# A change to a kernel

A Trainium2 kernel in raw Bass. Each change is traced through the code before it is run; then its result is given, and at the end why.

## The inputs

From the reference program:

~~~python
kernel_name = 'mk_decoder_preln_d4_seqx_r8_a0a6e4'
~~~

The reference program's inputs, by name, type and shape:

~~~text
x: float32 [16, 128, 128]
ctx_1024: float32 [16, 128, 128]
fside_SxS2_0: float32 [128, 128]
L0_attn_W_attn: float32 [128, 384]
L0_attn_W_proj: float32 [128, 128]
L0_xattn_ifgate_w: float32 [16, 384]
L0_xattn_ifgate_b: float32 [16]
L0_xattn_outnorm_w: float32 [128]
L0_ffn_w_gate: float32 [128, 8]
L0_ffn_w_noise: float32 [128, 8]
L0_ffn_Wd: float32 [8, 128, 64]
L0_ffn_bd: float32 [8, 64]
L0_ffn_Wu: float32 [8, 64, 128]
L0_ffn_bu: float32 [8, 128]
L1_attn_rotation_params: float32 [16, 8]
L1_attn_entangle_params: float32 [16, 8]
L1_xattn_ln_g: float32 [128]
L1_xattn_ln_b: float32 [128]
L1_xattn_cln_g: float32 [128]
L1_xattn_cln_b: float32 [128]
L1_xattn_Wq: float32 [128, 1024]
L1_xattn_Wkv: float32 [128, 128]
L1_xattn_Wo: float32 [1024, 128]
L1_xattn_Wff1: float32 [128, 1024]
L1_xattn_Wff2: float32 [512, 128]
L1_ffn_W1: float32 [512, 128]
L1_ffn_b1: float32 [512]
L1_ffn_W2: float32 [128, 512]
L1_ffn_b2: float32 [128]
L1_ffn_scale: float32 []
L2_attn_W_in: float32 [128, 512]
L2_attn_conv_w: float32 [256, 1, 4]
L2_attn_conv_b: float32 [256]
L2_attn_W_x: float32 [256, 96]
L2_attn_W_dt: float32 [64, 256]
L2_attn_b_dt: float32 [256]
L2_attn_A_log: float32 [256, 16]
L2_attn_D_param: float32 [256]
L2_attn_W_out: float32 [256, 128]
L2_xattn_W_q: float32 [128, 1024]
L2_xattn_W_k: float32 [128, 1024]
L2_xattn_W_v: float32 [128, 1024]
L2_xattn_W_out: float32 [1024, 128]
L2_xattn_b_out: float32 [128]
L2_ffn_w_gate: float32 [352, 128]
L2_ffn_w_up: float32 [352, 128]
L2_ffn_w_down: float32 [128, 352]
L3_attn_Wq: float32 [128, 512]
L3_attn_bq: float32 [512]
L3_attn_Wk: float32 [128, 512]
L3_attn_bk: float32 [512]
L3_attn_Wv: float32 [128, 512]
L3_attn_bv: float32 [512]
L3_attn_Wo: float32 [512, 128]
L3_attn_bo: float32 [128]
L3_attn_alpha: float32 [8, 64]
L3_attn_aug_param: float32 [1, 8, 64]
L3_attn_ln_scale: float32 [128]
L3_attn_ln_bias: float32 [128]
L3_xattn_w: float32 [1, 1, 128]
L3_xattn_u: float32 [1, 1, 128]
L3_ffn_gate_w: float32 [14, 128]
L3_ffn_w1: float32 [14, 128, 256]
L3_ffn_b1: float32 [14, 256]
L3_ffn_w2: float32 [14, 256, 128]
L3_ffn_b2: float32 [14, 128]
~~~

## The kernel

This version passes the check below. Parts that the changes do not touch are left out, as marked.

~~~python
from contextlib import ExitStack
import numpy as np
import concourse.bass as bass
from concourse import mybir
from concourse.alu_op_type import AluOpType as ALU
F32 = mybir.dt.float32
BF16 = mybir.dt.bfloat16
U32 = mybir.dt.uint32
I32 = mybir.dt.int32
ACT = mybir.ActivationFunctionType
AX = mybir.AxisListType
P = 128
NB = 16
D = 128
QUAD = 4
NQ = NB // QUAD
TOK = NB * P
QT = QUAD * P
FP4 = 16
FP4_LINKS = 8
NEG = -1.0e30
# ... lines 22 to 28 stand in the diff
    "l1_xattn": dict(ln_g=(128, 1), ln_b=(128, 1), cln_g=(128, 1), cln_b=(128, 1), wq=(128, 1024), wkk=(128, 128),
                     wv=(128, 64), wo=(128, 1024), wff1=(128, 1024), wff2=(128, 512)),
    "l1_ffn": dict(w1=(128, 512), b1=(128, 4), w2=(128, 512), b2=(1, 128), scale=(128, 1)),
    "l2_mamba": dict(w_in=(128, 512), conv_w=(128, 8), conv_b=(128, 2), w_x=(128, 256), w_bc=(128, 192), w_dt=(128, 256),
                     b_dt=(128, 2), a_log=(128, 32), d_skip=(128, 2), w_out=(128, 256)),
    "l2_xattn": dict(wq=(128, 1024), wk=(128, 1024), wv=(128, 1024), wo=(128, 1024), b_out=(1, 128), bias=(128, 128)),
    "l2_ffn": dict(wg=(128, 384), wu=(128, 384), wd=(128, 352)),
    "l3_attn": dict(wq=(128, 512), wk=(128, 512), wv=(128, 512), bq=(128, 4), bk=(128, 4), bv=(128, 4),
                    wo=(128, 512), bo=(1, 128), alpha=(128, 4), aug=(128, 4), ln_scale=(128, 128),
                    ln_bias=(128, 128), heads=(128, 32)),
    "l3_rwkv": dict(w=(128, 1), u=(128, 1)),
    "l3_moe": dict(gate=(128, 14), w1=(128, 3584), b1=(128, 28), w2=(128, 3584), b2=(14, 128)),
}
EARLY = ("l0_attn", "l0_mlstm", "l0_moe", "l1_attn", "l1_xattn", "l1_ffn")
def spans(group):
    at, out = 0, {}
    for name, (rows, cols) in LAYOUT[group].items():
# ... lines 46 to 49 left out
    _, lo, hi = spans(group)[0][name]
# ... lines 51 to 53 left out
def after(eng, sem, value):
    if whole(value) and value <= 0:
        return
    eng.wait_ge(sem, value)
def heads4(ap):
    return ap.rearrange("p (h k) -> p h k", h=4)
def along(ap, shape):
    return ap.unsqueeze(len(ap.shape)).broadcast_to(shape)
# ... lines 62 to 68 left out
class Scope:
    def __init__(self, nc, G, tag):
        self.nc, self.G, self.tag, self.stack, self.sems = nc, G, tag, ExitStack(), []
# ... lines 72 to 77 left out
    def sb(self, name, shape, dt=F32):
        return self.stack.enter_context(self.nc.sbuf_tensor(f"{self.tag}_{name}", shape, dt))
    def sem(self, name):
        handle = self.nc.alloc_semaphore(f"{self.tag}_{name}")
        self.sems.append(handle)
        return handle
    def block(self):
        return self.stack.enter_context(self.nc.Block())
# ... lines 86 to 93 left out
class Link:
    def __init__(self, eng, sem, base=0):
        self.eng, self.sem, self.base, self.n = eng, sem, base, 0
    def __call__(self, ins):
        self.n += 1
        ins.then_inc(self.sem, 1)
        self.eng.wait_ge(self.sem, self.base + self.n)
    def note(self, ins):
        self.n += 1
        ins.then_inc(self.sem, 1)
    def catch(self):
        self.eng.wait_ge(self.sem, self.base + self.n)
def row_stats(nc, s, src, eps, twice=False):
# ... lines 107 to 116 left out
    def stats_of(dve, half):
# ... lines 118 to 122 left out
        both, apart, spread, apart2 = (small[:, n, bs] for n in range(4))
# ... lines 124 to 150 left out
def layernorm(nc, G, tag, weights, src=None, outT=None, eps=1e-5, gT=None, bT=None, also=None, also_act=None,
# ... lines 152 to 154 left out
    first, G.started = not G.started, True
    spent, G.spent = G.spent, []
    for handle in G.cleared:
        nc.release_semaphore(handle)
    G.cleared = []
    with Scope(nc, G, f"ln_{tag}") as s:
        mean, rs, rstd, stats_of, rstd_of = row_stats(nc, s, src, eps, twice)
        normed, turned, stored = (s.sem(n) for n in ("normed", "turned", "stored"))
        block = s.block()
        @block.sync
        def _(sp):
            if fetch:
                for group in EARLY:
                    sp.wait_ge(G.loaded[group], 16)
                sp.dma_start(G.pack[fetch], G.aps[fetch]).then_inc(G.loaded[fetch], 16)
            clear_spent(nc, G, sp, spent)
            for group in (weights, *more) if weights else ():
                sp.wait_ge(G.loaded[group], 16)
# ... lines 173 to 192 left out
        def _(pool):
            for half in range(2):
                rstd_of(pool, half)
            if also_pool:
                also_pool(pool)
        @block.tensor
        def _(pe):
            if first:
                pe.wait_ge(G.loaded["const"], 16)
            for q in range(NQ):
                pe.wait_ge(normed, QUAD * (q + 1))
                for j in range(QUAD):
                    mm = nc.tensor.transpose(G.ps[:, q, j * P:(j + 1) * P], G.xn[:, q * QUAD + j, :], G.c["ident"])
                mm.then_inc(turned, 1)
        @block.scalar
        def _(act):
            if also_act:
                also_act(act)
            if weights and gT is not None:
                act.wait_ge(G.loaded[weights], 16)
            for q in range(NQ):
                act.wait_ge(turned, q + 1)
                dst, bank = outT[:, q * QUAD:(q + 1) * QUAD, :], heads4(G.ps[:, q, :])
                if gT is None:
                    nc.scalar.copy(dst, bank).then_inc(stored, 1)
                else:
                    nc.scalar.activation(dst, bank, ACT.Identity, bias=bT, scale=gT).then_inc(stored, 1)
class Heads:
    def __init__(self, tag, dv, narrow, v_cols, kvT, proj, end, reader, w, q_cols=P, k_cols=P, scale=None, q_scale=None,
                 b_out=None, mask=None, bias=None, on_keys=None):
        self.tag, self.dv, self.narrow = tag, dv, narrow
        self.q_cols, self.k_cols, self.v_cols, self.kvT = q_cols, k_cols, v_cols, kvT
        self.proj, self.end, self.reader, self.w = proj, end, reader, w
        self.scale, self.q_scale, self.b_out = scale, q_scale, b_out
        self.mask, self.bias, self.on_keys = mask, bias, on_keys
# ... lines 228 to 230 left out
    dv, narrow = cfg.dv, cfg.narrow
# ... lines 232 to 235 left out
        q_sb = s.sb("q", [P, 2, cfg.q_cols])
        k_sb = s.sb("k", [P, 2, cfg.k_cols])
        v_sb = s.sb("v", [P, 2, cfg.v_cols]) if cfg.v_cols else None
        src = s.sb("src", [P, 2, P])
        k_one = s.sb("k_one", [P, 2, 512]) if narrow else None
        biased = s.sb("biased", [P, 2, 512]) if cfg.bias else None
        probs = s.sb("probs", [P, 2, 512])
        probsT = s.sb("probsT", [P, 2, 512])
        neg_max = s.sb("neg_max", [P, 2, 4])
        row_sum = s.sb("row_sum", [P, 2, 16])
        recip = s.sb("recip", [P, 16])
# ... lines 247 to 251 left out
            oT = s.sb("oT", [P, 1, P])[:]
# ... lines 253 to 278 left out
        block = s.block()
# ... lines 280 to 299 left out
            def turn(u, hg):
                after(pe, exped, u + 1)
                after(pe, copied, u + 1 - len(T))
                for g in range(4):
                    mm = nc.tensor.transpose(of(T, hg)[:, g * P:(g + 1) * P],
                                             probs[:, hg % 2, g * P:(g + 1) * P], G.c["ident"])
                mm.then_inc(turned, 1)
# ... lines 307 to 410 left out
                copy = nc.scalar.copy if me == "A" else nc.vector.tensor_copy
# ... lines 412 to 415 left out
            copy = nc.scalar.copy if me == "A" else nc.vector.tensor_copy
# ... lines 417 to 536 left out
    def __init__(self, tag, kvT, w, proj, own_keys, b_out=None, bias=None):
        self.tag, self.kvT, self.w, self.proj, self.own_keys, self.b_out, self.bias = tag, kvT, w, proj, own_keys, b_out, bias
# ... lines 539 to 541 left out
def wide_attention(nc, G, cfg):
    U, DV = 4, 64
    T_LAG, V_LAG = 3, 4
    STEPS = NB * U
    SCALE = DV ** -0.5
    chunks = 8 if cfg.own_keys else 1
    n_proj = len(cfg.proj)
    with Scope(nc, G, cfg.tag) as s:
        q_sb = s.sb("q", [P, 2, 8, P])
        k_sb = s.sb("k", [P, 2, chunks, 2 * P])
        v_sb = s.sb("v", [P, 2, 1024 if cfg.own_keys else DV])
        biased = s.sb("biased", [P, 2, 512]) if cfg.bias else None
        probs = s.sb("probs", [P, 4, 4, P])
        probsT = s.sb("probsT", [P, 2, 4, P])
        neg_max = s.sb("neg_max", [P, 2, 4])
        row_sum = s.sb("row_sum", [P, 4, 4])
        recip = s.sb("recip", [P, 2, 4])
        oT = s.sb("oT", [P, 2, 8, P])
# ... lines 560 to 563 left out
        S_BANK, T_BANK, P_BANK, O_BANK, OUT_BANK = (0, 1), 2, (3, 6), (4, 5), 7
        names = [name for name, *_ in cfg.proj]
        N_Q, N_K, N_V = 2, sum(n[0] == "k" for n in names), sum(n[0] in "v" or n == "kv" for n in names)
        block = s.block()
# ... lines 568 to 581 left out
        def _(pe):
# ... lines 583 to 598 left out
            def scores(t):
# ... lines 600 to 612 left out
            def turn(t):
                pe.wait_ge(normed, t + 1)
                after(pe, copied, t)
                for g in range(4):
                    mm = nc.tensor.transpose(G.ps[:, T_BANK, g * P:(g + 1) * P], probs[:, t % 4, g, :], G.c["ident"])
                mm.then_inc(turned, 1)
            def times_v(t):
# ... lines 620 to 626 left out
                if cfg.own_keys:
                    for g in range(4):
                        rows, h = slice(DV * (g % 2), DV * (g % 2) + DV), wide_head(u, g)
# ... lines 630 to 636 left out
            def finish(b):
                pe.wait_ge(o_copied, 2 * (b + 1))
                after(pe, added, b)
                for c in range(8):
                    mm = nc.tensor.matmul(G.ps[:, OUT_BANK, 0:P], oT[:, b % 2, c, :], cfg.w["o"][:, c * P:(c + 1) * P],
                                          start=c == 0, stop=c == 7 and cfg.b_out is None)
                if cfg.b_out is not None:
                    mm = nc.tensor.matmul(G.ps[:, OUT_BANK, 0:P], G.c["ones_row"], cfg.b_out, start=False, stop=True)
                mm.then_inc(out_made, 1)
# ... lines 646 to 659 left out
        def take(eng, me, n, name, b):
# ... lines 661 to 663 left out
            copy = nc.scalar.copy if me == "A" else nc.vector.tensor_copy
# ... lines 665 to 670 left out
            if name == "kv":
                copy(k_sb[0:DV, b % 2, 0, 0:P], bank[0:DV, 0:P])
                copy(k_sb[DV:P, b % 2, 0, P:2 * P], bank[DV:P, 0:P]).then_inc(k_set, 1)
                copy(v_sb[:, b % 2, :], bank[:, P:P + DV]).then_inc(v_set, 1)
            elif name[0] == "v":
                c0 = 512 * int(name[1])
                copy(v_sb[:, b % 2, c0:c0 + 512], bank).then_inc(v_set, 1)
            elif name[0] == "q":
                c0 = 4 * int(name[1])
                nc.scalar.activation(q_sb[:, b % 2, c0:c0 + 4, :], heads4(bank), ACT.Copy, scale=SCALE).then_inc(q_set, 1)
            else:
                c0 = 4 * int(name[1])
                copy(k_sb[0:DV, b % 2, c0:c0 + 4, 0:P], heads4(bank[0:DV, :]))
                copy(k_sb[DV:P, b % 2, c0:c0 + 4, P:2 * P], heads4(bank[DV:P, :])).then_inc(k_set, 1)
        def take_o(eng, me, t):
            b, u = t // U, t % U
            half = u // 2
            eng.wait_ge(summed, t + 1)
            if b > 1:
                eng.wait_ge(out_made, b - 1)
            copy = nc.scalar.copy if me == "A" else nc.vector.tensor_copy
            copy(oT[:, b % 2, 4 * half:4 * half + 4, :], heads4(G.ps[:, O_BANK[half], :])).then_inc(o_copied, 1)
        @block.scalar
        def _(act):
            for n, name in enumerate(names):
                take(act, "A", n, name, 0)
            for t in range(STEPS + V_LAG + 1):
                if t < STEPS:
                    act.wait_ge(maxed, t + 1)
                    after(act, turned, t - 3)
                    values = biased[:, t % 2, :] if cfg.bias else G.ps[:, S_BANK[t % 2], :]
                    for g in range(4):
                        ins = nc.scalar.activation(probs[:, t % 4, g, :], values[:, g * P:(g + 1) * P], ACT.Exp,
                                                   bias=neg_max[:, t % 2, g:g + 1], accum_out=row_sum[:, t % 4, g:g + 1])
                    ins.then_inc(exped, 1)
# ... lines 706 to 711 left out
        def _(dve):
            nc.vector.memset(k_sb[:], 0.0).then_inc(padded, 1)
# ... lines 714 to 716 left out
            for t in range(STEPS + V_LAG + 2):
                if t < STEPS:
                    dve.wait_ge(scored, t + 1)
                    after(dve, exped, t - 1)
                    values = G.ps[:, S_BANK[t % 2], :]
                    if cfg.bias:
                        nc.vector.tensor_tensor(biased[:, t % 2, :], values, cfg.bias(t % U), ALU.add).then_inc(bias_added, 1)
                        dve.wait_ge(bias_added, t + 1)
                        values = biased[:, t % 2, :]
                    nc.vector.tensor_reduce(neg_max[:, t % 2, :], heads4(values), AX.X, ALU.max, negate=True).then_inc(maxed, 1)
                    for n, name, b in at_step(t):
                        take(dve, "V", n, name, b)
                if T_LAG <= t < STEPS + T_LAG:
                    v = t - T_LAG
                    dve.wait_ge(turned, v + 1)
                    after(dve, summed, v - 1)
                    nc.vector.tensor_copy(probsT[:, v % 2, :, :], heads4(G.ps[:, T_BANK, :])).then_inc(copied, 1)
                if 1 <= t < STEPS + 1:
                    v = t - 1
                    dve.wait_ge(exped, v + 1)
                    after(dve, normed, v - 1)
                    nc.vector.reciprocal(recip[:, v % 2, :], row_sum[:, v % 4, :]).then_inc(inverted, 1)
                v = t - V_LAG
                if not cfg.own_keys and 0 <= v < STEPS and v % 2 == 1:
                    take_o(dve, "V", v)
                if t >= V_LAG + U and (t - V_LAG - U) % U == 1:
                    b = (t - V_LAG - U) // U
                    dve.wait_ge(out_made, b + 1)
                    nc.vector.tensor_tensor(G.x[:, b, :], G.x[:, b, :], G.ps[:, OUT_BANK, 0:P], ALU.add).then_inc(added, 1)
        @block.gpsimd
        def _(pool):
            for t in range(STEPS):
# ... lines 749 to 761 stand in the diff
        q_scale = s.sb("q_scale", [P, 1])
        own = s.sem("own")
# ... lines 764 to 771 stand in the diff
        self.ew = s.sb("ew", [P, 1])
        self.keep = s.sb("keep", [P, QUAD, 2 + P])
        self.ek = s.sb("ek", [P, NB, 2 + P])
        self.ekv = s.sb("ekv", [P, NB, 2 + P])
        self.cur = s.sb("cur", [P, NB, P])
        self.cur_v = s.sb("cur_v", [P, NB, P])
        self.scans = [s.sb(f"scan{n}", [P, QUAD, 2 + P]) for n in range(4)]
        self.num = s.sb("num", [P, QUAD, P])
        self.den = s.sb("den", [P, QUAD, P])
        self.zeroed, self.exped, self.own, self.own_set, self.summed, self.den_set, self.num_set, self.inverted, self.used = (
            s.sem("wkv_" + n) for n in (
                "zeroed", "exped", "own", "own_set", "summed", "den_set", "num_set", "inverted", "used"))
    def exponentials(self, act):
        nc, G = self.nc, self.G
# ... lines 786 to 789 left out
        nc.scalar.activation(self.cur[:], G.ctxT[:], ACT.Exp, bias=self.w["u"]).then_inc(self.exped, 1)
    def earlier_values(self, pool):
        nc, G = self.nc, self.G
        for rows in (self.ek, self.ekv):
            nc.gpsimd.memset(rows[:, :, 0:1], 0.0)
            nc.gpsimd.memset(rows[:, :, 1 + P:2 + P], 0.0)
        pool.wait_ge(self.exped, 1)
# ... lines 797 to 799 left out
    def decay(self, pool):
# ... lines 801 to 806 left out
    def scan(self, dve, q):
# ... lines 808 to 816 left out
        for out, n in ((self.num, 0), (self.den, 1)):
            ins = nc.vector.tensor_tensor(out[:], scans[n][:, :, 0:P], scans[n + 2][:, :, 2:2 + P], ALU.add)
        ins.then_inc(self.summed, 1)
    def add_own(self, pool, q):
        nc, quad = self.nc, slice(q * QUAD, (q + 1) * QUAD)
        pool.wait_ge(self.summed, q + 1)
# ... lines 823 to 825 left out
    def invert(self, dve, q, j):
        dve.wait_ge(self.den_set, q + 1)
        self.nc.vector.reciprocal(self.den[:, j, :], self.den[:, j, :]).then_inc(self.inverted, 1)
    def divide(self, pool, q):
        pool.wait_ge(self.num_set, q + 1)
        pool.wait_ge(self.inverted, QUAD * (q + 1))
# ... lines 832 to 847 left out
def swiglu(nc, G, w, wkv):
    CH = 4
    with Scope(nc, G, "swiglu") as s:
        gate = s.sb("gate", [P, 2, QT])
        hidden = s.sb("hidden", [P, CH, QT])
        made, gated, multiplied, out_made, added = (s.sem(n) for n in ("made", "gated", "multiplied", "out_made", "added"))
        block = s.block()
# ... lines 855 to 879 left out
        def _(act):
            with act.Fori(0, NQ) as q:
                for c in range(CH):
                    act.wait_ge(made, CH * q + c + 1)
                    if c < 2:
                        act.wait_ge(multiplied, CH * q)
                    else:
                        act.wait_ge(multiplied, CH * q + c - 1)
                    nc.scalar.activation(gate[:, c % 2, :], G.ps[:, 2 * (c % 2), :], ACT.Silu).then_inc(gated, 1)
# ... lines 889 to 906 left out
        def _(pool):
            wkv.own_values(pool)
            for q in range(NQ):
                wkv.add_own(pool, q)
                wkv.divide(pool, q)
def l1_ffn(nc, G):
    w = G.w["l1_ffn"]
    K = 32
    layernorm(nc, G, "l1_ffn", "l1_ffn")
    with Scope(nc, G, "l1_ffn") as s:
# ... lines 917 to 923 left out
        zeroed, padded, shifted, staged, low1, low2, w1_set, w2_set, h_made, gelued, out_made, added = (
# ... lines 925 to 930 left out
        block = s.block()
        @block.sync
        def _(sp):
            sp.dma_start(moved[1:K, :, :], G.xn[0:K - 1, :, :]).then_inc(shifted, 16)
# ... lines 935 to 991 left out
                    nc.vector.scalar_tensor_tensor(w1[:, slot, :], G.ps[:, 0, :], w["scale"], w["w1"], ALU.mult,
                                                   ALU.add).then_inc(w1_set, 1)
                    dve.wait_ge(low2, b + 1)
                    after(dve, out_made, b - 1)
                    nc.vector.scalar_tensor_tensor(w2[:, slot, :], G.ps[:, 1, :], w["scale"], w["w2"], ALU.mult,
                                                   ALU.add).then_inc(w2_set, 1)
# ... lines 998 to 1008 left out
        def _(act):
            def body(i, k):
                b, slot = 2 * i + k, k % 2
                if whole(b) and b >= NB:
                    return
                act.wait_ge(h_made, b + 1)
                after(act, out_made, b - 1)
                for c in range(4):
                    ins = nc.scalar.activation(hT[:, slot, c * P:(c + 1) * P], G.ps[:, 2 + slot, c * P:(c + 1) * P],
                                               ACT.Gelu, bias=w["b1"][:, c:c + 1])
                ins.then_inc(gelued, 1)
            bodies(act, body)
# ... lines 1021 to 1023 left out
        bias = s.sb("bias", [P, 16, P])
# ... lines 1025 to 1027 left out
                nc.vector.tensor_scalar(bias[:, i, :], w["bias"], 2.0 ** -(wide_head(i // 4, i % 4) + 1), None, ALU.mult)\
# ... lines 1029 to 1059 left out
    E, CH = 8, 4
# ... lines 1061 to 1067 left out
        total = s.sb("total", [P, NB])
# ... lines 1069 to 1074 left out
         added) = (s.sem(n) for n in ("scored", "own", "padded", "shifted", "exped", "gates_set", "turned", "gatesT_set",
                                      "staged", "made", "relued", "multiplied", "out_made", "added"))
        block = s.block()
# ... lines 1078 to 1084 left out
                mm = nc.tensor.transpose(G.ps[0:E, 4 + b // 4, (b % 4) * P:(b % 4 + 1) * P], gates[:, b, :], G.c["ident"])
# ... lines 1086 to 1152 left out
        def _(pool):
            nc.gpsimd.memset(gatesT[:], 0.0).then_inc(padded, 1)
            nc.gpsimd.memset(gatesT_q[:], 0.0).then_inc(padded, 1)
            pool.wait_ge(gatesT_set, 1)
            with pool.Fori(0, NQ // 2) as i:
                for k in range(2):
                    q = 2 * i + k
                    pool.wait_ge(out_made, 2 * i)
                    nc.gpsimd.tensor_copy(gatesT_q[0:E, k, :].rearrange("p (b t) -> p b t", b=QUAD),
                                          gatesT[0:E, bass.ds(q * QUAD, QUAD), :]).then_inc(staged, 1)
def l0_mlstm(nc, G):
    w = G.w["l0_mlstm"]
    H, DH, CAP, EPS = 8, 16, 15.0, 5e-5
    W = DH + 1
# ... lines 1167 to 1169 left out
    with Scope(nc, G, "l0_mlstm") as s:
# ... lines 1171 to 1173 left out
        zeros = s.sb("zeros", [P, P])
# ... lines 1175 to 1186 left out
        decay = s.sb("decay", [P, 2, H, P])
# ... lines 1188 to 1197 left out
        E_BANK, S_BANK, O_BANK = (0, 1), (2, 3, 4, 5), (6, 7)
        block = s.block()
# ... lines 1200 to 1243 left out
            nc.tensor.transpose(G.ps[:, 6, 0:P], floor_row[:], G.c["ident"]).then_inc(cols_turned, 1)
# ... lines 1245 to 1323 left out
            nc.vector.tensor_scalar(bias15[:], w["bias"], 1.0 / CAP, None, ALU.mult)
# ... lines 1325 to 1328 left out
                link.note(nc.vector.tensor_scalar(minus[:, n, :], G.c["ident"][0:R3, 0:R3], -1.0, None, ALU.mult))
            link.catch()
            nc.vector.tensor_copy(thrice[:], G.c["ident"].rearrange("p (q k) -> p q k", q=NQ).unsqueeze(2)
                                  .broadcast_to([P, NQ, 3, 32])).then_inc(minus_set, 1)
# ... lines 1333 to 1347 left out
            def normalize(pair):
                dve.wait_ge(summed, 2 * (pair + 1))
                after(dve, added, pair - 1)
                sums = G.ps[:, O_BANK[pair % 2], 0:2 * H * W].rearrange("p (b h w) -> p b h w", b=2, w=W)
                link(nc.vector.tensor_reduce(den[:], sums[:, :, :, DH:W], AX.X, ALU.max, apply_absolute_value=True))
                link(nc.vector.scalar_tensor_tensor(den[:], den[:], EPS, floor_col[:, 2 * pair:2 * pair + 2, :], ALU.add, ALU.max))
                link(nc.vector.reciprocal(den[:], den[:]))
                nc.vector.tensor_tensor(hid[:, pair % 2, :, :, :], sums[:, :, :, 0:DH], along(den[:], [P, 2, H, DH]), ALU.mult)\
                  .then_inc(o_read, 1)
# ... lines 1357 to 1395 left out
def l2_mamba(nc, G):
    w = G.w["l2_mamba"]
    NS, TAPS = 16, 4
    M = 2 * NS
# ... lines 1400 to 1407 left out
    with Scope(nc, G, "l2_mamba") as s:
# ... lines 1409 to 1439 left out
        B_BANK, C_BANK, DA_BANK, SUM_BANK, X_BANK = 0, 1, (2, 3), (4, 5), (6, 7)
        XD_BANK, DT_BANK, OUT_BANK, BC_BANK = 6, 6, 6, 7
        block = s.block()
        bank4 = lambda n: heads4(G.ps[:, n, :])
        flat = lambda a: a.rearrange("p b t -> p (b t)")
        at = lambda t: (t // NS, t % NS)
# ... lines 1446 to 1509 left out
                nc.tensor.matmul(G.ps[:, SUM_BANK[half], :], G.c["ident"], hc[:, t % 4, half, :], start=False,
                                 stop=n == NS - 1).then_inc((sum0, sum1)[half], 1)
# ... lines 1512 to 1726 left out
            def add(q):
                dve.wait_ge(out_made, q + 1)
                x = G.x[:, q * QUAD:(q + 1) * QUAD, :]
                nc.vector.tensor_tensor(x, x, bank4(OUT_BANK), ALU.add).then_inc(added, 1)
            for half in range(2):
                nc.vector.tensor_scalar(skip[:, half, :], G.c["ident"], w["d_skip"][:, half:half + 1], None, ALU.mult)
# ... lines 1733 to 1750 left out
                link.note(nc.vector.tensor_scalar(minus[:, n, :], G.c["ident"][0:3 * M, 0:3 * M], -1.0, None, ALU.mult))
# ... lines 1752 to 1822 left out
    scale, inverse = (m[:, 0:n] for m in small)
    blocks = lambda a: a.rearrange("p (n k) -> p n k", k=FP4)
    link(v.tensor_reduce(scale, src, AX.X, ALU.max, apply_absolute_value=True))
# ... lines 1826 to 1853 left out
        block = s.block()
# ... lines 1855 to 1901 left out
                    mm = nc.tensor.transpose(G.ps[:, 0, j * P:(j + 1) * P], xq[:, j, :], G.c["ident"])
# ... lines 1903 to 1914 left out
                def turn(j):
                    pe.wait_ge(h_copied, QUAD * q + max(j - 1, 0))
                    for c, (lo, rows) in enumerate(CH):
                        mm = nc.tensor.transpose(G.ps[0:rows, (5, 7)[j % 2], c * P:(c + 1) * P], hid[:, j, lo:lo + rows],
                                                 G.c["ident"])
                    mm.then_inc(h_turned, 1)
# ... lines 1921 to 1968 left out
def l3_attn(nc, G):
    w = G.w["l3_attn"]
    H, DH, CH = 8, 64, 4
    layernorm(nc, G, "l3_attn", "l3_attn")
    with Scope(nc, G, "l3_attn") as s:
        decay = s.sb("decay", [P, CH])
# ... lines 1975 to 1977 left out
        q_sb = s.sb("q", [P, CH, QT])
        qk = s.sb("qk", [P, CH, QT])
# ... lines 1980 to 2000 left out
        Q_BANK, K_BANK, S_BANK, T_BANK, V_BANK, P_BANK, O_BANK = (0, 1), (2, 3), 4, 5, (6, 4), (7, 5), 3
# ... lines 2002 to 2013 left out
            def project(q, js):
                pe.wait_ge(o_set, CH * (q + 1))
                after(pe, out_copied, q)
                for j in js:
                    for c in range(CH):
                        nc.tensor.matmul(G.ps[:, O_BANK, j * P:(j + 1) * P], o[:, c, j * P:(j + 1) * P],
                                         w["wo"][:, c * D:(c + 1) * D], start=c == 0, stop=False)
                    mm = nc.tensor.matmul(G.ps[:, O_BANK, j * P:(j + 1) * P], G.c["ones_row"], w["bo"], start=False, stop=True)
                if QUAD - 1 in js:
                    mm.then_inc(out_made, 1)
# ... lines 2024 to 2138 left out
            def add(link, q):
                dve.wait_ge(rstd, q + 1)
                for j in range(QUAD):
                    link.note(nc.vector.tensor_scalar(out[:, j, :], out[:, j, :], mean[:, j:j + 1], rs[:, j:j + 1],
                                                      ALU.subtract, ALU.mult))
                link.catch()
                link(nc.vector.tensor_tensor(out[:], out[:], w["ln_scale"].unsqueeze(1).broadcast_to([P, QUAD, D]), ALU.mult))
                link(nc.vector.tensor_tensor(out[:], out[:], w["ln_bias"].unsqueeze(1).broadcast_to([P, QUAD, D]), ALU.add))
                x = G.x[:, bass.ds(q * QUAD, QUAD), :]
                nc.vector.tensor_tensor(x, x, out[:], ALU.add).then_inc(added, 1)
# ... lines 2149 to 2192 left out
        def _(pool):
            nc.gpsimd.memset(neg_half[:], -0.5).then_inc(exponent, 1)
            pool.wait_ge(exponent, 1)
            with pool.Fori(0, NQ) as q:
                pool.wait_ge(var_ready, q + 1)
                nc.gpsimd.tensor_tensor(rs, ve, neg_half[:], ALU.pow).then_inc(rstd, 1)
# ... lines 2199 to 2223 left out
        def _(pool):
            for half in range(2):
                rstd_of(pool, half)
        @block.tensor
        def _(pe):
            for q in range(NQ):
                for j in range(QUAD):
                    mm = nc.tensor.transpose(G.ps[:, q, j * P:(j + 1) * P], G.wkv[:, q * QUAD + j, :], G.c["ident"])
                mm.then_inc(turned, 1)
        @block.scalar
        def _(act):
            for b in range(NB):
                if b % HALF == 0:
                    act.wait_ge(shifted, 1 + b // HALF)
                nc.scalar.activation(r[:, b, :], G.x[:, b, :], ACT.Sigmoid, bias=shift[:, b:b + 1], scale=rs[:, b:b + 1])\
                  .then_inc(r_set, 1)
def l3_moe(nc, G):
# ... lines 2241 to 2243 left out
    with Scope(nc, G, "l3_moe") as s:
# ... lines 2245 to 2306 left out
        def _(pool):
            pool.wait_ge(gatesT_set, 1)
            with pool.Fori(0, NQ) as q:
                pool.wait_ge(bias_made, q)
                nc.gpsimd.tensor_copy(gates_one[:], gatesT[:, bass.ds(q * QUAD, QUAD), :]).then_inc(gated_copied, 1)
        @block.scalar
        def _(act):
# ... lines 2314 to 2318 left out
            with act.Fori(0, NQ) as q:
                for e in range(E):
                    act.wait_ge(h_made, E * q + e + 1)
                    act.wait_ge(y_made, E * q + max(e - 1, 0))
                    for c in range(CH):
                        ins = nc.scalar.activation(hidden[:, e % 2, c, :], G.ps[:, 2 * (e % 2) + c, :], ACT.Gelu,
                                                   bias=w["b1"][:, e * CH + c:e * CH + c + 1])
# ... lines 2326 to 2365 left out
    def _(sp):
        half = NB // 2
        for n in range(2):
            sp.dma_start(G.x[:, n * half:(n + 1) * half, :], aps["x"][:, n * half:(n + 1) * half, :])\
              .then_inc(G.loaded[f"x{n}"], 16)
        for group in LAYOUT:
            if group == "l3_moe":
                continue
            sp.dma_start(G.pack[group], aps[group]).then_inc(G.loaded[group], 16)
            if group == "l0_attn":
                sp.dma_start(G.ctxT[:], aps["ctxT"]).then_inc(G.loaded["ctxT"], 16)
                sp.dma_start(G.ctx1[:], aps["ctx1"]).then_inc(G.loaded["ctx1"], 16)
# ... lines 2378 to 2384 left out
def store(nc, G, out):
    with Scope(nc, G, "store") as s:
        stored = s.sem("stored")
        block = s.block()
        @block.sync
        def _(sp):
            sp.dma_start(out, G.x[:]).then_inc(stored, 16)
            sp.wait_ge(stored, 16)
# ... lines 2393 to 2396 left out
def program(nc, aps, out, sublayers=None):
    stack = ExitStack()
    with stack:
        G = State()
        def sb(name, shape, dt=F32):
            return stack.enter_context(nc.sbuf_tensor(name, shape, dt))
# ... lines 2403 to 2417 left out
        at = 0
        for group in LAYOUT:
            cols, total = spans(group)
# ... lines 2421 to 2437 left out
def constants():
# ... lines 2439 to 2443 left out
    decay = np.where(back >= 0, values[np.clip(back, 0, P - 1)], 0.0)
    later = np.where(back >= 0, 0.0, NEG)
    heads = np.repeat(np.eye(16), 8, axis=0)
    heads16 = np.repeat(np.eye(8), 16, axis=0) / 4.0
    sel_e = np.repeat(np.eye(8), 64, axis=1)
    pairs = np.zeros((P, 8))
    pairs[2 + 2 * np.arange(8), np.arange(8)] = 1.0
    return dict(ident=np.eye(P), mask_qk=later, mask_kq=later.T, decay=decay.T, heads=heads, heads16=heads16, sel_e=sel_e,
                pairs=pairs, rows3=np.tile(np.eye(32), (4, 1)) * (np.arange(P)[:, None] < 96), pair16=np.tile(np.repeat(np.eye(2), 16, axis=0), (4, 1)) / 4.0)
def by_rows(w, rows=P):
    n = w.shape[0] // rows
    return w.reshape(n, rows, -1).transpose(1, 0, 2).reshape(rows, -1)
def by_feature(v, rows=P):
    return v.reshape(-1, rows).T
def heads_of_64(w):
# ... lines 2459 to 2470 stand in the diff
    L["l0_moe"] = dict(wg=a["L0_ffn_w_gate"], wd=a["L0_ffn_Wd"].transpose(1, 0, 2).reshape(D, 512),
                       bd=by_feature(a["L0_ffn_bd"]), wu=by_rows(a["L0_ffn_Wu"].reshape(512, D)), bu=a["L0_ffn_bu"])
    L["l1_attn"] = dict(rot=a["L1_attn_rotation_params"].reshape(D, 1), ent=a["L1_attn_entangle_params"].reshape(D, 1))
    wkv = a["L1_xattn_Wkv"]
    L["l1_xattn"] = dict(ln_g=by_feature(a["L1_xattn_ln_g"]), ln_b=by_feature(a["L1_xattn_ln_b"]),
                         cln_g=by_feature(a["L1_xattn_cln_g"]), cln_b=by_feature(a["L1_xattn_cln_b"]),
                         wq=heads_of_64(a["L1_xattn_Wq"]), wkk=np.tile(wkv[:, :64], (1, 2)), wv=wkv[:, 64:],
                         wo=rows_of_64(a["L1_xattn_Wo"]), wff1=a["L1_xattn_Wff1"], wff2=by_rows(a["L1_xattn_Wff2"]))
    L["l1_ffn"] = dict(w1=a["L1_ffn_W1"].T, b1=by_feature(a["L1_ffn_b1"]), w2=by_rows(a["L1_ffn_W2"].T),
                       b2=a["L1_ffn_b2"][None, :], scale=np.broadcast_to(a["L1_ffn_scale"], (P, 1)))
    L["l2_mamba"] = dict(w_in=a["L2_attn_W_in"], conv_w=by_rows(a["L2_attn_conv_w"].reshape(2 * P, 4)),
                         conv_b=by_feature(a["L2_attn_conv_b"]), w_x=by_rows(bc_first(a["L2_attn_W_x"])),
                         w_bc=by_rows(np.tile(a["L2_attn_W_x"][:, 64:], (1, 3))),
                         w_dt=np.concatenate([np.zeros_like(a["L2_attn_W_dt"]), a["L2_attn_W_dt"]]),
                         b_dt=by_feature(a["L2_attn_b_dt"]), a_log=by_rows(a["L2_attn_A_log"]),
                         d_skip=by_feature(a["L2_attn_D_param"]), w_out=by_rows(a["L2_attn_W_out"]))
    L["l2_xattn"] = dict(wq=heads_of_64(a["L2_xattn_W_q"]), wk=heads_of_64(a["L2_xattn_W_k"]), wv=a["L2_xattn_W_v"],
                         wo=rows_of_64(a["L2_xattn_W_out"]), b_out=a["L2_xattn_b_out"][None, :], bias=a["fside_SxS2_0"])
    rows352 = lambda m: by_rows(np.concatenate([m, np.zeros((384 - 352, D), m.dtype)]))
    L["l2_ffn"] = dict(wg=rows352(a["L2_ffn_w_gate"]), wu=rows352(a["L2_ffn_w_up"]), wd=a["L2_ffn_w_down"])
    heads = np.zeros((P, 4, 8))
# ... lines 2492 to 2494 left out
    L["l3_attn"] = dict(wq=a["L3_attn_Wq"], wk=a["L3_attn_Wk"], wv=a["L3_attn_Wv"], bq=b("bq"), bk=b("bk"), bv=b("bv"),
                        wo=by_rows(a["L3_attn_Wo"]), bo=a["L3_attn_bo"][None, :], alpha=b("alpha"), aug=b("aug_param"),
# ... lines 2497 to 2502 left out
def packed(group, arrays):
    cols, total = spans(group)
# ... lines 2505 to 2528 left out
~~~

## The check

Each version is built for the chip and then run in the instruction-level simulator with its race detector on. The run must end, and the outputs must be finite and agree with the reference within bounds. A version can fail by a data race, a semaphore race, a deadlock, NaN or inf, wrong values, a read of memory that it has not written, or a refusal by the build. The simulator fills memory that was never written with NaN and refuses most reads of bytes that still belong to an earlier tile.

## Change 1, to the kernel above

~~~diff
--- before.py
+++ after.py
@@ -22,7 +22,7 @@
 LAYOUT = {
     "const": dict(ident=(128, 128), mask_qk=(128, 128), mask_kq=(128, 128), decay=(128, 128),
                   heads=(128, 16), heads16=(128, 8), sel_e=(8, 512), pairs=(128, 8), rows3=(128, 32), pair16=(128, 2)),
-    "l0_attn": dict(wq=(128, 128), wk=(128, 128), wv=(128, 128), wo=(128, 128)),
+    "l0_attn": dict(wq=(128, 128), wk=(128, 128), wv=(128, 128), wo=(128, 512)),
     "l0_mlstm": dict(wg=(128, 48), bias=(128, 2), gain=(128, 128)),
     "l0_moe": dict(wg=(128, 8), wd=(128, 512), bd=(128, 4), wu=(128, 512), bu=(8, 128)),
     "l1_attn": dict(rot=(128, 1), ent=(128, 1)),
@@ -749,13 +749,237 @@
                 pool.wait_ge(inverted, t + 1)
                 nc.gpsimd.tensor_tensor(probs[:, t % 4, :, :], probs[:, t % 4, :, :], along(recip[:, t % 2, :], [P, 4, P]), ALU.mult)\
                   .then_inc(normed, 1)
+def narrow_attention(nc, G, tag, w=None, q_scale=None):
+    H, DH, U, VP = 16, 8, 2, 32
+    SCALE = DH ** -0.5
+    STEPS = NB * U
+    projected = w is not None
+    ON_ACT = 2
+    T_LAG = 3 if projected else 2
+    V_LAG = T_LAG + 1
+    OUT_LAG = V_LAG + (2 if projected else 1)
+    with Scope(nc, G, tag) as s:
+        q_sb = s.sb("q", [P, 2, P])
+        k_sb = s.sb("k", [P, 2, P]) if projected else None
+        v_sb = s.sb("v", [P, 2, H, VP])
+        k_one = s.sb("k_one", [P, 2, 4, P])
+        probs = s.sb("probs", [P, 4, 8, P])
+        probsT = s.sb("probsT", [P, 2, 8, P])
+        neg_max = s.sb("neg_max", [P, 2, 8])
+        row_sum = s.sb("row_sum", [P, 2, 8])
+        row_recip = s.sb("row_recip", [P, 2, 8])
+        recip = s.sb("recip", [P, 2, H])
+        o_sb = s.sb("o", [P, 2, H, DH])
+        oT = s.sb("oT", [P, 2, 4, P])
+        mask4 = s.sb("mask4", [P, 4])
+        (masked, p_made, p_taken, q_set, v_set, k_ready, scored, maxed, exped, row_summed, row_inverted, evened, turned, copied, summed,
+         o_copied, o_turned, inverted, normed, out_made, added) = (s.sem(n) for n in (
+             "masked", "p_made", "p_taken", "q_set", "v_set", "k_ready", "scored", "maxed", "exped", "row_summed", "row_inverted",
+             "evened", "turned", "copied", "summed", "o_copied", "o_turned", "inverted", "normed", "out_made", "added"))
+        O_BANK, X_BANK = 6, 7
+        Q, K, V, E = (slice(n * P, (n + 1) * P) for n in range(4))
+        block = s.block()
+        at = lambda t: (t // U, t % U)
+        s_bank = lambda t: 2 * (t % 2)
+        S_of = lambda t: G.ps[:, s_bank(t):s_bank(t) + 2, :].rearrange("p b n -> p (b n)")
+        T_all = G.ps[:, 4:6, :].rearrange("p b n -> p (b n)")
+        O_of = lambda s_: G.ps[:, O_BANK, 2 * s_ * P:2 * (s_ + 1) * P].rearrange("p (i q) -> p i q", i=2)
+        by_head = lambda a, h: a.rearrange("p (h k) -> p h k", h=h)
+        @block.tensor
+        def _(pe):
+            def project(b):
+                after(pe, p_taken, b)
+                after(pe, added, b - 4)
+                tokens = G.xnT[:, b, :]
+                nc.tensor.matmul(G.ps[:, X_BANK, Q], w["wq"], tokens, start=True, stop=True)
+                nc.tensor.matmul(G.ps[:, X_BANK, K], w["wk"], tokens, start=True, stop=True)
+                nc.tensor.matmul(G.ps[:, X_BANK, V], tokens, w["wv"], start=True, stop=True).then_inc(p_made, 1)
+            def scores(t):
+                b, s_ = at(t)
+                if s_ == 0:
+                    pe.wait_ge(k_ready, b + 1)
+                    pe.wait_ge(q_set, b + 1)
+                after(pe, exped, t - 1)
+                if projected:
+                    for n in range(2):
+                        nc.tensor.matmul(G.ps[:, s_bank(t) + n, :], G.ident_bf[:], G.mask_qk_bf[:].unsqueeze(1).broadcast_to([P, 4, P]),
+                                         start=True, stop=False, skip_group_check=True)
+                for n in range(2):
+                    rows = slice(64 * s_ + 32 * n, 64 * s_ + 32 * n + 32)
+                    mm = nc.tensor.matmul(G.ps[:, s_bank(t) + n, :], q_sb[rows, b % 2, :], k_one[rows, b % 2, :, :],
+                                          start=not projected, stop=True, skip_group_check=True)
+                mm.then_inc(scored, 1)
+            def turn(t):
+                if projected:
+                    pe.wait_ge(evened, t + 1)
+                else:
+                    pe.wait_ge(exped, t + 1)
+                after(pe, copied, t)
+                for g in range(8):
+                    mm = nc.tensor.transpose(T_all[:, g * P:(g + 1) * P], probs[:, t % 4, g, :], G.c["ident"])
+                mm.then_inc(turned, 1)
+            def times_v(t):
+                b, s_ = at(t)
+                pe.wait_ge(copied, t + 1)
+                if s_ == 0:
+                    if projected:
+                        pe.wait_ge(p_taken, b + 1)
+                    else:
+                        pe.wait_ge(v_set, b + 1)
+                after(pe, o_copied, t)
+                for g in range(8):
+                    h, j = 8 * s_ + g, g % 4
+                    mm = nc.tensor.matmul(O_of(s_)[VP * j:VP * (j + 1), g // 4, :], v_sb[:, b % 2, h, :], probsT[:, t % 2, g, :],
+                                          start=True, stop=True, skip_group_check=True)
+                mm.then_inc(summed, 1)
+            def finish(b):
+                pe.wait_ge(o_copied, U * (b + 1))
+                if projected:
+                    pe.wait_ge(p_taken, min(b + 5, NB))
+                    for i in range(4):
+                        mm = nc.tensor.matmul(G.ps[:, X_BANK, E], oT[:, b % 2, i, :], w["wo"][:, i * P:(i + 1) * P],
+                                              start=i == 0, stop=i == 3, skip_group_check=True)
+                    mm.then_inc(out_made, 1)
+                else:
+                    after(pe, normed, b)
+                    for i in range(4):
+                        mm = nc.tensor.transpose(G.ps[:, X_BANK, i * P:(i + 1) * P], oT[:, b % 2, i, :], G.c["ident"])
+                    mm.then_inc(o_turned, 1)
+            if projected:
+                project(0)
+                pe.wait_ge(p_taken, 1)
+            else:
+                pe.wait_ge(masked, 2)
+            for t in range(STEPS + OUT_LAG + 1):
+                b, s_ = at(t)
+                if t < STEPS:
+                    scores(t)
+                if projected and s_ == 0 and b + 1 < NB:
+                    project(b + 1)
+                if T_LAG <= t < STEPS + T_LAG:
+                    turn(t - T_LAG)
+                if V_LAG <= t < STEPS + V_LAG:
+                    times_v(t - V_LAG)
+                v = t - OUT_LAG
+                if 0 <= v < STEPS and v % U == U - 1:
+                    finish(v // U)
+        @block.scalar
+        def _(act):
+            def take(b):
+                act.wait_ge(p_made, b + 1)
+                after(act, scored, U * (b - 1))
+                after(act, k_ready, b - 1)
+                nc.scalar.copy(k_sb[:, b % 2, :], G.ps[:, X_BANK, K])
+                nc.scalar.activation(q_sb[:, b % 2, :], G.ps[:, X_BANK, Q], ACT.Copy, scale=SCALE).then_inc(q_set, 1)
+                after(act, summed, U * (b - 1))
+                nc.scalar.copy(v_sb[:, b % 2, :, 0:DH], by_head(G.ps[:, X_BANK, V], H)).then_inc(p_taken, 1)
+            def take_o(t):
+                b, s_ = at(t)
+                act.wait_ge(summed, t + 1)
+                if projected:
+                    after(act, out_made, b - 1)
+                else:
+                    after(act, o_turned, b - 1)
+                nc.scalar.copy(oT[:, b % 2, 2 * s_:2 * s_ + 2, :], O_of(s_)).then_inc(o_copied, 1)
+            if projected:
+                act.wait_ge(masked, 2)
+                take(0)
+            for t in range(STEPS + V_LAG + 1):
+                b, s_ = at(t)
+                if t < STEPS:
+                    act.wait_ge(maxed, t + 1)
+                    after(act, turned, t - 3)
+                    if projected:
+                        after(act, row_inverted, t - 1)
+                    for g in range(8):
+                        total = row_sum[:, t % 2, g:g + 1] if projected and g < ON_ACT else None
+                        ins = nc.scalar.activation(probs[:, t % 4, g, :], S_of(t)[:, g * P:(g + 1) * P], ACT.Exp,
+                                                   bias=neg_max[:, t % 2, g:g + 1], accum_out=total)
+                    ins.then_inc(exped, 1)
+                if projected and s_ == 0 and b + 1 < NB:
+                    take(b + 1)
+                if V_LAG <= t < STEPS + V_LAG:
+                    take_o(t - V_LAG)
+        @block.vector
+        def _(dve):
+            def sums(t):
+                dve.wait_ge(exped, t + 1)
+                nc.vector.tensor_reduce(row_sum[:, t % 2, ON_ACT:], probs[:, t % 4, ON_ACT:, :], AX.X, ALU.add).then_inc(row_summed, 1)
+                dve.wait_ge(row_summed, t + 1)
+                after(dve, evened, t - 1)
+                nc.vector.reciprocal(row_recip[:, t % 2, :], row_sum[:, t % 2, :]).then_inc(row_inverted, 1)
+            def normalize(b):
+                out = by_head(G.ps[:, X_BANK, :], H)
+                dve.wait_ge(o_turned, b + 1)
+                nc.vector.reciprocal(recip[:, b % 2, :], out[:, :, DH]).then_inc(inverted, 1)
+                dve.wait_ge(inverted, b + 1)
+                nc.vector.tensor_tensor(o_sb[:, b % 2, :, :], out[:, :, 0:DH], along(recip[:, b % 2, :], [P, H, DH]), ALU.mult)\
+                  .then_inc(normed, 1)
+                dve.wait_ge(normed, b + 1)
+                nc.vector.tensor_tensor(G.x[:, b, :], G.x[:, b, :], o_sb[:, b % 2, :, :].rearrange("p h d -> p (h d)"), ALU.add)\
+                  .then_inc(added, 1)
+            def add(b):
+                dve.wait_ge(out_made, b + 1)
+                nc.vector.tensor_tensor(G.x[:, b, :], G.x[:, b, :], G.ps[:, X_BANK, E], ALU.add).then_inc(added, 1)
+            heads = G.c["heads"].rearrange("p (r i) -> p i r", r=4)
+            nc.vector.tensor_reduce(mask4[:], heads, AX.X, ALU.max).then_inc(masked, 1)
+            nc.vector.memset(v_sb[:, :, :, DH:VP], 0.0).then_inc(masked, 1)
+            if not projected:
+                dve.wait_ge(masked, 2)
+                nc.vector.memset(v_sb[:, :, :, DH:DH + 1], 1.0).then_inc(masked, 1)
+            for t in range(STEPS + OUT_LAG + 1):
+                b, s_ = at(t)
+                if t < STEPS:
+                    dve.wait_ge(scored, t + 1)
+                    after(dve, exped, t - 1)
+                    nc.vector.tensor_reduce(neg_max[:, t % 2, :], by_head(S_of(t), 8), AX.X, ALU.max, negate=True).then_inc(maxed, 1)
+                if projected and 1 <= t < STEPS + 1:
+                    sums(t - 1)
+                if T_LAG <= t < STEPS + T_LAG:
+                    v = t - T_LAG
+                    dve.wait_ge(turned, v + 1)
+                    after(dve, summed, v - 1)
+                    if projected:
+                        nc.vector.tensor_tensor(probsT[:, v % 2, :, :], by_head(T_all, 8),
+                                                G.c["decay"].unsqueeze(1).broadcast_to([P, 8, P]), ALU.mult).then_inc(copied, 1)
+                    else:
+                        nc.vector.tensor_copy(probsT[:, v % 2, :, :], by_head(T_all, 8)).then_inc(copied, 1)
+                v = t - OUT_LAG
+                if 0 <= v < STEPS and v % U == U - 1:
+                    if projected:
+                        add(v // U)
+                    else:
+                        normalize(v // U)
+        @block.gpsimd
+        def _(pool):
+            def keys(b):
+                if projected:
+                    pool.wait_ge(q_set, b + 1)
+                    source = k_sb[:, b % 2, :]
+                else:
+                    source = G.xnT[:, b, :]
+                after(pool, scored, U * (b - 1))
+                if not projected:
+                    nc.gpsimd.tensor_tensor(q_sb[:, b % 2, :], source, q_scale.broadcast_to([P, P]), ALU.mult).then_inc(q_set, 1)
+                nc.gpsimd.tensor_tensor(k_one[:, b % 2, :, :], source.unsqueeze(1).broadcast_to([P, 4, P]),
+                                        along(mask4[:], [P, 4, P]), ALU.mult).then_inc(k_ready, 1)
+                if not projected:
+                    after(pool, summed, U * (b - 1))
+                    nc.gpsimd.tensor_copy(v_sb[:, b % 2, :, 0:DH], by_head(G.xn[:, b, :], H)).then_inc(v_set, 1)
+            pool.wait_ge(masked, 2 if projected else 3)
+            keys(0)
+            for t in range(STEPS + 1):
+                b, s_ = at(t)
+                if projected and t > 0:
+                    v = t - 1
+                    pool.wait_ge(row_inverted, v + 1)
+                    part = probs[:, v % 4, :, :]
+                    nc.gpsimd.tensor_tensor(part, part, along(row_recip[:, v % 2, :], [P, 8, P]), ALU.mult).then_inc(evened, 1)
+                if s_ == 0 and b + 1 < NB:
+                    keys(b + 1)
 def l0_attn(nc, G):
     layernorm(nc, G, "l0_attn", "l0_attn")
-    w = G.w["l0_attn"]
-    attention(nc, G, Heads(
-        tag="l0_attn", dv=8, narrow=True, v_cols=P, kvT=G.xnT, proj=[("qk", 0, 2), ("v", 2, 2)], end=[("t0", 3, 0), ("p", 3, 2)],
-        reader=dict(qk="A", v="A", t0="A", p="V"), w=dict(q=w["wq"], k=w["wk"], v=w["wv"], o=w["wo"]), scale=8 ** -0.5,
-        mask=G.mask_qk_bf[:].unsqueeze(1).broadcast_to([P, 4, P]), on_keys=G.c["decay"]))
+    narrow_attention(nc, G, "l0_attn", w=G.w["l0_attn"])
 def l1_attn(nc, G):
     w = G.w["l1_attn"]
     with Scope(nc, G, "l1_attn_in") as s:
@@ -764,8 +988,7 @@
         def prepare(dve):
             nc.vector.scalar_tensor_tensor(q_scale[:], w["rot"], 8 ** -0.5, w["ent"], ALU.mult, ALU.mult).then_inc(own, 1)
         layernorm(nc, G, "l1_attn", "l1_attn", also=prepare)
-        attention(nc, G, Heads(tag="l1_attn", dv=8, narrow=True, v_cols=0, kvT=G.xnT, proj=[], end=[], reader={}, w={},
-                               q_scale=q_scale[:]))
+        narrow_attention(nc, G, "l1_attn", q_scale=q_scale[:])
 class Wkv:
     def __init__(self, nc, G, s):
         self.nc, self.G, self.w = nc, G, G.w["l3_rwkv"]
@@ -2459,12 +2682,16 @@
     return w.reshape(-1, 2, 2, 4, 64).transpose(0, 1, 3, 2, 4).reshape(-1, 1024)
 def rows_of_64(w):
     return by_rows(w.reshape(2, 2, 4, 64, -1).transpose(0, 2, 1, 3, 4).reshape(1024, -1))
+def rows_in_quadrants(w):
+    spread = np.zeros((4, 4, 32, w.shape[1]))
+    spread[:, :, :8] = w.reshape(4, 4, 8, -1)
+    return by_rows(spread.reshape(512, -1))
 def bc_first(w):
     return np.concatenate([w[:, 64:], np.zeros_like(w[:, 64:]), w[:, :64]], axis=1)
 def laid_out(a):
     wa = a["L0_attn_W_attn"]
     L = {"const": constants()}
-    L["l0_attn"] = dict(wq=wa[:, :128], wk=wa[:, 128:256], wv=wa[:, 256:], wo=a["L0_attn_W_proj"])
+    L["l0_attn"] = dict(wq=wa[:, :128], wk=wa[:, 128:256], wv=wa[:, 256:], wo=rows_in_quadrants(a["L0_attn_W_proj"]))
     gates = a["L0_xattn_ifgate_w"]
     L["l0_mlstm"] = dict(wg=by_rows(gates.T), bias=np.tile(a["L0_xattn_ifgate_b"].reshape(2, 8), (1, NB)).T,
                          gain=np.broadcast_to(a["L0_xattn_outnorm_w"], (P, D)))
~~~

### Trace

1. The diff, hunk by hunk.
- `LAYOUT["l0_attn"]`: `wo` grows from (128, 128) to (128, 512), 1536 more bytes per partition in that pack.
- New `narrow_attention`: SBUF buffers q, k, v, k_one, probs (4 slots), probsT, neg_max, row_sum, row_recip, recip, o, oT, mask4. PSUM banks are S 0-3, T 4-5, O 6, X 7. It has 21 semaphores.
- `l0_attn` calls it with `w`, `l1_attn` with `q_scale`.
- `rows_in_quadrants` spreads `W_proj` into 512 rows.

2. Layout of `wo`. `w.reshape(4, 4, 8, -1)` puts head 4i+j at quadrant j of chunk i. The O side writes `O_of(s_)[VP * j:VP * (j + 1), g // 4, :]` with j = g % 4. For s_=1, g=5 the head is 13, chunk 2*1+1=3, quadrant 1, so 4*3+1=13. `oT[:, b % 2, 2 * s_:2 * s_ + 2, :]` gives the same chunk. Rows 8..31 of each quadrant are zero in the weights, and they are zero in `v_sb` by the memset of `DH:VP`. This agrees.

3. Head mask. `heads` is eye(16) repeated 8 times, so partition p has head p//8. The view `"p (r i) -> p i r"` with r=4 reduces over r, so mask4[p, i] is 1 where (p//8)%4 == i. The rows `64 * s_ + 32 * n` cover heads 8s+4n..8s+4n+3, one per i, so column block i of bank n is head 8s+4n+i. That is head g of step s. The operands start at partitions 0/32/64/96, which the Trainium skill's TensorE page names as legal tile rows. The two row tiles of one step write different banks.

4. Space. The largest new buffer is probs, 4*8*128*4 = 16384 bytes. All the new buffers come to about 40 KiB, and they live in their own scope. `wide_attention` already holds q 8 KiB, k 16 KiB, v 8 KiB, probs 8 KiB, oT 8 KiB and more when it has its own keys, so the new scope is not the peak. The `l0_attn` pack grows by 1.5 KiB. The full total cannot be formed from the printed lines.

5. Constants of the projected call: T_LAG = 3, V_LAG = 4, OUT_LAG = 6, STEPS = 32. PE order in one iteration t: `scores(t)`, then `project(b + 1)` if t is even, then `turn(t - 3)`, `times_v(t - 4)`, and the finish. ACT order: exp(t), then `take(b + 1)` if t is even, then `take_o(t - 4)`.

6. First trips.
- PE: `project(0)` has no wait. p_made=1. It then waits `p_taken` 1.
- ACT: `take(0)` has only non-positive `after` values. q_set=1, p_taken=1.
- Pool: `keys(0)` waits q_set 1 and gives k_ready=1.
- PE t=0: scores(0). `project(1)` waits `p_taken >= 1`, met. p_made=2.
- DVE reduces, ACT exps step 0, and `take(1)` has `after(act, summed, 0)`, which is skipped. p_taken=2.
- PE t=1: scores(1), exped condition 0 skipped.
- PE t=2: scores(2) needs k_ready 2, q_set 2, exped 1, all obtainable. `project(2)` waits `p_taken >= 2`, met. p_made=3.

7. ACT t=1: exp(1), exped=2. ACT t=2: exp(2) waits maxed 3 and row_inverted 1. DVE gives row_inverted 1 through `sums(0)` in its t=1, so this is met and exped=3. Then `take(2)`: p_made 3 is met, `after(act, scored, 2)` is met, `after(act, k_ready, 1)` is met. The k and q copies run, q_set=3. Next comes `after(act, summed, U * (b - 1))` with b=2, which is a wait for `summed >= 2`.

8. Who raises `summed` to 2? Only `mm.then_inc(summed, 1)` in `times_v`, so `times_v(0)` and `times_v(1)` must both run. They stand in PE iterations t=4 and t=5.

9. Can PE reach t=5?
- PE t=3: scores(3) waits exped 2, met. `turn(0)` waits evened 1. Pool gives that at its t=1 after row_inverted 1, and the pool's `keys(1)` needs only q_set 2.
- PE t=4: scores(4) waits k_ready 3, q_set 3 and exped 3. q_set 3 came before ACT's block. `keys(2)` on the pool follows evened 2 at its t=2, which needs row_inverted 2 from exped 2, so it is met. exped 3 is met.
- Then `project(3)` in the same iteration: `after(pe, p_taken, b)` with b=3 waits `p_taken >= 3`.

10. `p_taken` 3 comes from the last instruction of `take(2)`, which sits behind ACT's wait for `summed >= 2`. PE is held in `project(3)` at t=4, ahead of `turn(1)`, `times_v(0)` and `times_v(1)`. `summed` is still 0. Could another place raise either count? `p_taken` is incremented only in `take`, and `summed` only in `times_v`. `after` drops only values of 0 or less, and here they are 3 and 2. Each engine issues its own waits in order, so neither wait can be passed. PE waits on ACT and ACT waits on PE. The cycle does not depend on timing.

11. Bank 7, briefly. The last `finish(15)` at t=37 waits o_copied 32 and p_taken 16. `add(14)` on DVE reads E after out_made 15, and it stands in DVE's t=35, after the last `copied`. `take_o(31)` waits summed 32 and out_made 14. Nothing orders that read before the write of `finish(15)`, and the PSUM page of the Trainium skill says such a TensorE write beside a VectorE read of one bank collides. This is a second fault, at the tail, which is not reached.

12. The other path, `l1_attn`. There `project` and `take` are absent, and v comes from the pool in `keys(b)` after `summed` 2(b-1). `keys(2)` waits summed 2, from times_v(1), with V_LAG=3 in PE t=4. scores(4) in PE t=4 comes first and needs k_ready 3. In `keys`, q_set and k_ready are issued before the `summed` wait, so PE goes on. Of v_set, times_v(0) and times_v(1) need only 1. No cycle appears here.

13. Weighing. The cycle of steps 7 to 10 is met in the first sublayer, near step 4 of 32, on every schedule. The bank 7 race of step 11 lies at the end of the same function and comes later. The forecast is a hang: PE in `project(3)` on `p_taken >= 3`, ACT in `take(2)` on `summed >= 2`.

Verdict before the run: it deadlocks (chance of passing: 3 in 100).

### Result

The version deadlocked.

~~~text
DeadlockException: Deadlock detected!
simulate(): machine quiescent with 20 timeline(s) still parked — deadlock:
  Core 0: PE waits for ACT, ACT waits for PE.
  The program has branches, so an instruction said to be still to come may never run.
  Core 0: PE is stuck at I-264 (Matmult, kernel.py:794): l0_attn_p_taken (Sem127) is 2 and must be >= 3. ACT I-1273 (TensorCopy, kernel.py:875) would add 1, but ACT is stuck at it; 13 more instructions would add to it.
  Core 0: ACT is stuck at I-1273 (TensorCopy, kernel.py:875): l0_attn_summed (Sem139) is 0 and must be >= 2. PE I-286 (Matmult, kernel.py:832) would add 1, but comes 20 instructions after I-264, where PE is stuck; 31 more instructions would add to it.
  Core 0: SP is stuck at I-2281 (EventSemaphore, just before kernel.py:91): barrier_Pool_Activation_PE_DVE_SP_release (Sem
~~~

## Trying a fix

Steps 7 to 10 found this fault. The message's PE line, p_taken 2 of 3, is `project(3)`; its ACT line, summed 0 of 2, is `take(2)`, guarding the two-slot `v_sb`. Step 11's unordered bank 7 tail also needs mending.

~~~diff
--- before.py
+++ after.py
@@ -762,5 +762,5 @@
         q_sb = s.sb("q", [P, 2, P])
         k_sb = s.sb("k", [P, 2, P]) if projected else None
-        v_sb = s.sb("v", [P, 2, H, VP])
+        v_sb = s.sb("v", [P, 4, H, VP])
         k_one = s.sb("k_one", [P, 2, 4, P])
         probs = s.sb("probs", [P, 4, 8, P])
@@ -830,5 +830,5 @@
                 for g in range(8):
                     h, j = 8 * s_ + g, g % 4
-                    mm = nc.tensor.matmul(O_of(s_)[VP * j:VP * (j + 1), g // 4, :], v_sb[:, b % 2, h, :], probsT[:, t % 2, g, :],
+                    mm = nc.tensor.matmul(O_of(s_)[VP * j:VP * (j + 1), g // 4, :], v_sb[:, b % 4, h, :], probsT[:, t % 2, g, :],
                                           start=True, stop=True, skip_group_check=True)
                 mm.then_inc(summed, 1)
@@ -837,4 +837,5 @@
                 if projected:
                     pe.wait_ge(p_taken, min(b + 5, NB))
+                    after(pe, added, b)
                     for i in range(4):
                         mm = nc.tensor.matmul(G.ps[:, X_BANK, E], oT[:, b % 2, i, :], w["wo"][:, i * P:(i + 1) * P],
@@ -872,6 +873,6 @@
                 nc.scalar.copy(k_sb[:, b % 2, :], G.ps[:, X_BANK, K])
                 nc.scalar.activation(q_sb[:, b % 2, :], G.ps[:, X_BANK, Q], ACT.Copy, scale=SCALE).then_inc(q_set, 1)
-                after(act, summed, U * (b - 1))
-                nc.scalar.copy(v_sb[:, b % 2, :, 0:DH], by_head(G.ps[:, X_BANK, V], H)).then_inc(p_taken, 1)
+                after(act, summed, U * (b - 3))
+                nc.scalar.copy(v_sb[:, b % 4, :, 0:DH], by_head(G.ps[:, X_BANK, V], H)).then_inc(p_taken, 1)
             def take_o(t):
                 b, s_ = at(t)
@@ -966,5 +967,5 @@
                 if not projected:
                     after(pool, summed, U * (b - 1))
-                    nc.gpsimd.tensor_copy(v_sb[:, b % 2, :, 0:DH], by_head(G.xn[:, b, :], H)).then_inc(v_set, 1)
+                    nc.gpsimd.tensor_copy(v_sb[:, b % 4, :, 0:DH], by_head(G.xn[:, b, :], H)).then_inc(v_set, 1)
             pool.wait_ge(masked, 2 if projected else 3)
             keys(0)
~~~

With four slots `take(b)` overwrites block b-4, so `summed >= 2 * (b - 3)` suffices. PE raises it at t=2b-3, before `project(b + 1)` at t=2b, and needs only `take_o(2b-8)`, already issued by ACT. `after(pe, added, b)` orders `add(b - 1)`, in DVE's t=2b+5, before `finish(b)` at t=2b+7. The slots add 4 KiB per partition, well below the wide scope's use. Left-out lines and a numeric fault hidden by the hang remain risks. Chance of passing: 80 in 100.

The patched version passed the check.

The run confirms that both paths end with agreeing outputs; the patched version was not run on a chip. The patch cures the hang, and the tail wait was not tested alone. "needs only `take_o(2b-8)`" is false: `times_v(2b-7)` also waits `copied` 2b-6. The price is 4 KiB per partition. In `keys`, `U * (b - 1)` stays, so l1 uses four slots under the two-slot wait.

## Why change 1 failed

The rule comes from the code: each engine meets its waits in program order, and here each wait needs an increment that stands behind the other wait. Before the change `l0_attn` ran through the older `attention`. A second rule covers the tail: the VectorE read of bank 7 in `add(14)` must be ordered before the TensorE write of `finish(15)`. A chip would hang too: the Trainium skill's "Debugging Trainium Hangs" lists unsatisfiable semaphore waits as a cause of hangs.

The trace in hindsight. The forecast was right, and steps 7 to 10 decided it. Step 4 rests partly on left-out allocation lines; its buffers add up to 40272 bytes.

The failing run settled the cycle in the projected path only. The l1 path of step 12 ran in the patched version, where it ended, with four slots for `v_sb` and its old wait on `summed`.

Step 11's second fault was not reached in the failing run, and no run showed it. Its count holds: `finish(15)` waits `o_copied` 32 and `p_taken` 16, while the last `copied` stands in DVE's t=34 and `add(14)` in t=35. The patched version does not have it, since `after(pe, added, b)` makes `finish(15)` wait for `add(14)`.

To carry over. When a software pipeline runs a projection ahead of its consumer on the same engine, compare the slot-reuse wait of the projected buffer with the lag of that consumer. The consumer that meets this wait must not stand behind, or itself need, an increment that comes after the wait.
